# A change to a kernel

A Trainium2 kernel in Tile for eight cores. Each change is traced through the code before it is run; then its result is given, and at the end why.

## The inputs

From the reference program:

~~~python
kernel_name = 'mk_adaln_d1_jaxref_r8_0d9c51'
~~~

The reference program's inputs, by name, type and shape, before any split over the cores:

~~~text
L0_attn_x: bfloat16 [2, 1024, 256]
L0_attn_Wq: bfloat16 [256, 256]
L0_attn_bq: bfloat16 [256]
L0_attn_Wk: bfloat16 [256, 256]
L0_attn_bk: bfloat16 [256]
L0_attn_Wv: bfloat16 [256, 256]
L0_attn_bv: bfloat16 [256]
L0_attn_Wo: bfloat16 [256, 256]
L0_attn_bo: bfloat16 [256]
L0_ffn_gate_w: bfloat16 [32, 256]
L0_ffn_w1: bfloat16 [32, 256, 176]
L0_ffn_w2: bfloat16 [32, 176, 256]
L0_ffn_w3: bfloat16 [32, 256, 176]
L0_ffn_sw1: bfloat16 [256, 352]
L0_ffn_sw2: bfloat16 [352, 256]
L0_ffn_sw3: bfloat16 [256, 352]
L0_c: bfloat16 [2, 256]
L0_wmod: bfloat16 [256, 1536]
~~~

## The kernel

This version passes the check below. Lines that stand in the diff are not repeated here, as marked.

~~~python
import numpy as np
import concourse.bass as bass
import concourse.tile as tile
from concourse import mybir
import ml_dtypes
BF = mybir.dt.bfloat16
F32 = mybir.dt.float32
ACTF = mybir.ActivationFunctionType
ALU = mybir.AluOpType
AX = mybir.AxisListType
GROUPS = [list(range(8))]
NE = 32
NI = 176
CAP = 256.0
TINY = float(np.finfo(np.float32).tiny)
def input_shard_spec():
    ax = ("core_a", "core_b", "hbm")
    return {
        "L0_attn_Wq": (None, ax),
        "L0_attn_Wk": (None, ax),
        "L0_attn_Wv": (None, ax),
        "L0_attn_bq": (ax,),
        "L0_attn_bk": (ax,),
    }
def _tables():
    bf = ml_dtypes.bfloat16
    ratio = np.float32(2.0 ** (-8.0 / 16))
    slopes = (ratio ** np.arange(1, 17, dtype=np.float32)).astype(np.float32)
    dist = np.arange(1 - 1024, 1, dtype=np.float32)
    auxr = np.zeros((8, 7, 1024), np.float32)
    for g in range(8):
        auxr[g, 0] = 1.0
        for h in range(2):
            v = (np.float32(4.0) * slopes[2 * g + h] * dist).astype(np.float32)
            hi = v.astype(bf).astype(np.float32)
            r = v - hi
            mid = r.astype(bf).astype(np.float32)
            lo = r - mid
            auxr[g, 1 + 3 * h] = hi
            auxr[g, 2 + 3 * h] = mid
            auxr[g, 3 + 3 * h] = lo
    auxl = np.zeros((7, 128), np.float32)
    for h in range(2):
        q0, k0 = 32 * h, 64 + 32 * h
        auxl[0, q0 + 16:q0 + 19] = 1.0
        auxl[0, k0 + 19:k0 + 22] = 1.0
        auxl[1 + 3 * h, q0 + 19] = -1.0
        for i in range(3):
            auxl[1 + 3 * h + i, k0 + 16 + i] = 1.0
    cw = np.zeros((8, 2, 16), np.float32)
    for p in range(8):
        cw[p, 0, 0:8] = np.arange(8) < p
        cw[p, 1, 0:8] = 1.0
        cw[p, 1, 8:16] = np.arange(8) < p
    ident = np.eye(128, dtype=np.float32)
    neg = -30000.0
    mkk = np.tril(np.full((128, 128), neg, np.float32), -1)
    tri = np.triu(np.ones((128, 128), np.float32), 1)
    ones = np.ones((128, 128), np.float32)
    sel = np.zeros((128, 128), np.float32)
    for h in range(2):
        sel[32 * h:32 * h + 16, h] = 1.0
        sel[64 + 32 * h:64 + 32 * h + 16, 2 + h] = 1.0
    mats = np.stack([ident, mkk, ones, tri, sel, mkk.T], axis=1)
    cw = np.ascontiguousarray(np.broadcast_to(cw[:, None], (8, 128, 2, 16)))
    return auxr.astype(bf), auxl.astype(bf), cw, mats.astype(bf)
def kernel(tc, ins, outs):
    nc = tc.nc
    x = ins["L0_attn_x"]
    out = outs[0]
    auxr_np, auxl_np, cw_np, mats_np = _tables()
    auxr_d = nc.inline_tensor(auxr_np, name="auxrtab")
    auxl_d = nc.inline_tensor(auxl_np, name="auxltab")
    cw_d = nc.inline_tensor(cw_np, name="cwtab")
    negi_d = nc.inline_tensor(np.ascontiguousarray(np.broadcast_to(-np.arange(1, 33, dtype=np.float32), (128, 32))), name="negitab")
    mats_d = nc.inline_tensor(mats_np, name="matstab")
    from contextlib import ExitStack
    with ExitStack() as st:
        sb = st.enter_context(tc.sbuf_pool(name="sb", bufs=1))
# ... lines 80 to 88 stand in the diff
                inc = cc.remote_dma_broadcast_einops(dst, src, remote_sem=r, **kw)
                cc.wait_inc(r, inc, acquire=[dst])
        pid = nc.sync.partition_id()
        xo = sb.tile([128, 2, 256], BF, name="xo")
        nc.sync.dma_start(out=xo[:], in_=x[:, bass.ds(pid * 128, 128), :].rearrange("b p d -> p b d"))
        c2 = sb.tile([2, 256], BF, name="c2")
        nc.scalar.dma_start(out=c2[:], in_=ins["L0_c"][:, :])
        mats = sb.tile([128, 6, 128], BF, name="mats")
        nc.scalar.dma_start(out=mats[:], in_=mats_d[:, :, :])
        ident, mkk, ones, tri, sel, mkq = [mats[:, i, :] for i in range(6)]
        wmod = sb.tile([128, 2, 1536], BF, name="wmod")
        wmsrc = ins["L0_wmod"].rearrange("(j p) m -> p j m", p=128)
        nc.scalar.dma_start(out=wmod[:, :, 0:512], in_=wmsrc[:, :, 0:512])
        auxr = sb.tile([7, 1024], BF, name="auxr")
        nc.sync.dma_start(out=auxr[:], in_=auxr_d[bass.ds(pid, 1), :, :].rearrange("g p t -> p (g t)"))
        auxl = sb.tile([7, 128], BF, name="auxl")
        nc.scalar.dma_start(out=auxl[:], in_=auxl_d[:, :])
        brow = sb.tile([1, 2, 32], BF, name="brow")
        wqkv = sb.tile([128, 3, 2, 32], BF, name="wqkv")
        for i, n in enumerate(["Wq", "Wk", "Wv"]):
# ... lines 109 to 115 stand in the diff
        nc.sync.dma_start(out=bvc[:], in_=ins["L0_attn_bv"].rearrange("(j p) -> p j", p=128))
        bor = sb.tile([1, 256], BF, name="bor")
        nc.sync.dma_start(out=bor[:], in_=ins["L0_attn_bo"].rearrange("(o m) -> o m", o=1))
        gw = sb.tile([32, 256], BF, name="gw")
        nc.sync.dma_start(out=gw[:], in_=ins["L0_ffn_gate_w"][:, :])
        cwt = sb.tile([128, 2, 16], F32, name="cwt")
        nc.sync.dma_start(out=cwt[:], in_=cw_d[bass.ds(pid, 1), :, :, :].rearrange("g p a k -> p (g a) k"))
        negi = sb.tile([128, 32], F32, name="negi")
        nc.sync.dma_start(out=negi[:], in_=negi_d[:, :])
        w13 = sb.tile([128, 2, 32, 352], BF, name="w13")
        w2s = sb.tile([128, 47, 256], BF, name="w2s")
        sw13 = sb.tile([128, 2, 2, 352], BF, name="sw13")
        w2flat = ins["L0_ffn_w2"].rearrange("e i d -> (e i) d")
        def load_w13(e0):
            return [nc.sync.dma_start(
                out=w13[:, wi, e0:e0 + 8, :],
                in_=ins["L0_ffn_" + n][e0:e0 + 8].rearrange("e (p j) i -> p e (j i)", j=2))
                for wi, n in enumerate(["w1", "w3"])]
        def load_w2(c0):
            return [nc.sync.dma_start(out=w2s[:, c0:c0 + 11, :],
                                      in_=w2flat[c0 * 128:(c0 + 11) * 128, :].rearrange("(c p) d -> p c d", p=128))]
        for wi, n in enumerate(["sw1", "sw3"]):
            nc.sync.dma_start(out=sw13[:, wi], in_=ins["L0_ffn_" + n].rearrange("(p j) i -> p j i", j=2))
        nc.sync.dma_start(out=w2s[:, 44:46, :], in_=ins["L0_ffn_sw2"][0:256, :].rearrange("(c p) d -> p c d", p=128))
        nc.sync.dma_start(out=w2s[0:96, 46, :], in_=ins["L0_ffn_sw2"][256:352, :])
        mrk = sb.tile([1, 4], BF, name="mrk")
        def gated(slot, src, loads):
            m = nc.gpsimd.tensor_copy(out=mrk[:, slot:slot + 1], in_=src)
# ... lines 144 to 166 stand in the diff
        scT = sb.tile([128, 2, 2], BF, name="scT")
        nc.vector.tensor_copy(out=scT[:], in_=ptp[:, 0:8].rearrange("p (j k) -> p j k", j=2)[:, :, 0:2])
        pm1 = sm("pm1")
# ... lines 170 to 207 stand in the diff
                in_=wqkv[:, i].rearrange("p j (h r) -> p j h r", h=2))
# ... lines 209 to 295 stand in the diff
                        nc.tensor.matmul(sp[:, c0:c0 + w], lhsT=qT[b][:, qi * 128:(qi + 1) * 128], rhs=kT[b][:, h, c0:c0 + w], start=True, stop=True)
                    nc.vector.tensor_tensor(out=sp[:, n - 128:n], in0=sp[:, n - 128:n], in1=mkq, op=ALU.add)
                    mf = wk.tile([128, 1], F32, name="mf")
                    nc.vector.tensor_reduce(out=mf[:], in_=sp[:, 0:n], axis=AX.X, op=ALU.max)
                    c = 32 * h + 20
# ... lines 301 to 331 stand in the diff
                    nc.tensor.transpose(pcxv[:, t, 32 * h:32 * h + 17], cx[hs, t * 128:(t + 1) * 128], ident[hs, hs])
            for h in range(2):
                rlf = wk.tile([128, 8], F32, name="rl")
                nc.vector.reciprocal(out=rlf[:], in_=pcxv[:, :, 32 * h + 16])
# ... lines 336 to 418 stand in the diff
            mk = sb.tile([128, 32], BF, name="mk%d" % b)
            m8 = sb.tile([128, 8], F32, name="m8%d" % b)
# ... lines 421 to 458 stand in the diff
                    for j in range(2):
                        if gi == 16:
                            rhs = sw13[:, wi, j, :]
                        else:
                            rhs = w13[:, wi, 2 * gi:2 * gi + 2, j * NI:(j + 1) * NI]
# ... lines 464 to 469 stand in the diff
                    for k in range(2):
                        e = 2 * gi + k
                        nc.vector.scalar_tensor_tensor(out=hw[:, e * NI:(e + 1) * NI], in0=hh[:, 512 + k * NI:512 + (k + 1) * NI],
                                                       scalar=wg[b][:, e:e + 1], in1=s[:, k * NI:(k + 1) * NI], op0=ALU.mult, op1=ALU.mult)
            def tr(chunks):
                ptm = sm("ptm", BF)
# ... lines 476 to 515 stand in the diff
            nc.vector.tensor_tensor(out=ob[:], in0=yo[:], in1=x1[:, b, :], op=ALU.add)
            coll(every[:, b], ob[:], repeat="R p f -> S p R f")
# ... lines 518 to 527 stand in the diff
~~~

## The check

Each version is built for the chip and then run in the instruction-level simulator with its race detector on. The run must end, and the outputs must be finite and agree with the reference within bounds. A version can fail by a data race, a semaphore race, a deadlock, NaN or inf, wrong values, a read of memory that it has not written, or a refusal by the build. The simulator fills memory that was never written with NaN and refuses most reads of bytes that still belong to an earlier tile. Tile gives a tile its slot at its first write; tiles of one tag take their slots in the order in which the code first writes them, while other ready work may be reordered; a deadlock over slots is found when the kernel is built.

## Change 1, to the kernel above

~~~diff
--- before.py
+++ after.py
@@ -80,9 +80,9 @@
         wk = st.enter_context(tc.sbuf_pool(name="wk", bufs=2))
         ps = st.enter_context(tc.psum_pool(name="ps", bufs=1))
         def big(name):
-            return ps.tile([128, 1024], F32, name=name, tag="big", bufs=2)
+            return ps.tile([128, 1024], F32, name=name, tag="big", bufs=3)
         def sm(name, dt=F32):
-            return ps.tile([128, 512 if dt == F32 else 1024], dt, name=name, tag="sm", bufs=4)
+            return ps.tile([128, 512 if dt == F32 else 1024], dt, name=name, tag="sm", bufs=2)
         def coll(dst, src, **kw):
             with tc.collective(replica_groups=GROUPS, shared_outs=[dst], sems=1) as cc:
                 (r,) = cc.sems
@@ -109,7 +109,8 @@
             nc.sync.dma_start(out=wqkv[:, i], in_=ins["L0_attn_" + n].rearrange("(j p) m -> p j m", p=128))
         for i, n in enumerate(["bq", "bk"]):
             nc.sync.dma_start(out=brow[:, i, :], in_=ins["L0_attn_" + n].rearrange("(o m) -> o m", o=1))
-        nc.scalar.dma_start(out=wmod[:, :, 512:1536], in_=wmsrc[:, :, 512:1536])
+        def wload2():
+            nc.scalar.dma_start(out=wmod[:, :, 512:1536], in_=wmsrc[:, :, 512:1536])
         wo = sb.tile([128, 2, 256], BF, name="wo")
         nc.sync.dma_start(out=wo[:], in_=ins["L0_attn_Wo"].rearrange("(j p) m -> p j m", p=128))
         bvc = sb.tile([128, 2], BF, name="bvc")
@@ -144,23 +145,68 @@
             for fn, i in loads:
                 for d in fn(i):
                     tc.add_manual_dep(d.ins, m.ins.name, mybir.DependencyInfo(mybir.DependencyClass.Sync, mybir.DependencyReason.DATA), reason="weights behind the exchange")
+        done = {}
+        heap = []
+        def start(t, gen):
+            heap.append([t, len(heap), gen])
+        def run():
+            waiting = []
+            now = 0.0
+            while heap or waiting:
+                assert heap, [w[0] for w in waiting]
+                heap.sort(key=lambda e: (e[0], e[1]))
+                t, i, gen = heap.pop(0)
+                now = max(now, t)
+                try:
+                    r = next(gen)
+                except StopIteration:
+                    r = None
+                if isinstance(r, str):
+                    if r in done:
+                        heap.append([now, i, gen])
+                    else:
+                        waiting.append((r, i, gen))
+                elif r is not None:
+                    heap.append([now + r, i, gen])
+                for w in [w for w in waiting if w[0] in done]:
+                    waiting.remove(w)
+                    heap.append([now, w[1], w[2]])
+        def half(name, dt=F32):
+            t = big(name)
+            return t[:, 0:512] if dt == F32 else t[:].bitcast(dt)[:, 0:1024]
+        junk = sb.tile([1, 8], F32, name="junk")
+        nc.vector.memset(junk[:], 0.0)
+        nc.scalar.activation(junk[:], junk[:], ACTF.Tanh)
+        wqp = sb.tile([128, 2, 128], BF, name="wqp")
+        nc.vector.memset(wqp[:], 0.0)
         mhalf = sb.tile([128, 8], F32, name="mhalf")
         nc.vector.memset(mhalf[:], -0.5)
-        wqp = sb.tile([128, 2, 128], BF, name="wqp")
-        nc.vector.memset(wqp[:], 0.0)
+        euler = sb.tile([128, 32], F32, name="euler")
+        nc.vector.memset(euler[:], float(np.e))
         vau, kz = [], []
         for b in range(2):
-            z = sb.tile([128, 2, 1024], BF, name="kz%d" % b)
-            nc.gpsimd.memset(z[:], 0.0)
-            kz.append(z)
             v = sb.tile([128, 8, 2, 17], BF, name="vau%d" % b)
-            nc.gpsimd.memset(v[:], 1.0)
+            nc.vector.memset(v[:], 1.0)
             vau.append(v)
+            kz.append(sb.tile([128, 2, 1024], BF, name="kz%d" % b))
+        nc.gpsimd.memset(kz[0][:], 0.0)
+        wload2()
         th = sb.tile([2, 256], F32, name="th")
         nc.scalar.activation(th[:], c2[:], ACTF.Tanh, scale=0.5)
         sc = sb.tile([2, 256], BF, name="sc")
         nc.vector.scalar_tensor_tensor(out=th[:], in0=th[:], scalar=1.0, in1=c2[:], op0=ALU.add, op1=ALU.mult)
         nc.vector.tensor_scalar_mul(out=sc[:], in0=th[:], scalar1=0.5)
+        def rstd(dst, var):
+            nc.vector.tensor_scalar_add(out=dst, in0=var, scalar1=1e-5)
+            nc.gpsimd.tensor_tensor(out=dst, in0=dst, in1=mhalf[:, 0:dst.shape[1]], op=ALU.pow)
+        stt = sb.tile([128, 2, 6], F32, name="stt")
+        mv = sb.tile([128, 2, 2], F32, name="mv")
+        rs = sb.tile([128, 2], F32, name="rs")
+        for b in range(2):
+            nc.vector.bn_stats(out=stt[:, b, :], in_=xo[:, b, :])
+        for b in range(2):
+            nc.vector.bn_aggr(out=mv[:, b, :], in_=stt[:, b, :])
+        rstd(rs[:], mv[:, :, 1])
         ptp = sm("ptp", BF)
         for j in range(2):
             nc.tensor.transpose(ptp[:, 4 * j:4 * j + 2], sc[:, j * 128:(j + 1) * 128], ident[0:2, 0:2])
@@ -170,38 +216,33 @@
         for k in range(4):
             for j in range(2):
                 nc.tensor.matmul(pm1[:, 2 * k:2 * k + 2], lhsT=wmod[:, j, k * 128:(k + 1) * 128], rhs=scT[:, j, :], start=j == 0, stop=j == 1)
+        xn = sb.tile([128, 2, 256], BF, name="xn")
+        for b in range(2):
+            nc.vector.tensor_scalar(out=xn[:, b, :], in0=xo[:, b, :], scalar1=mv[:, b, 0:1], scalar2=rs[:, b:b + 1], op0=ALU.subtract, op1=ALU.mult)
         sac = sb.tile([128, 2, 2], F32, name="sac")
         cac = sb.tile([128, 2, 2], F32, name="cac")
         pm1v = pm1[:, 0:8].rearrange("p (k j r) -> p k j r", k=2, j=2)
         nc.vector.tensor_copy(out=sac[:], in_=pm1v[:, 0])
         nc.vector.tensor_scalar_add(out=cac[:], in0=pm1v[:, 1], scalar1=1.0)
-        def layernorm(src, dst, nt, tag):
-            stt = sb.tile([128, nt, 6], F32, name="stt" + tag)
-            mv = sb.tile([128, nt, 2], F32, name="mv" + tag)
-            rs = sb.tile([128, nt], F32, name="rs" + tag)
-            for t in range(nt):
-                nc.vector.bn_stats(out=stt[:, t, :], in_=src(t))
-                nc.vector.bn_aggr(out=mv[:, t, :], in_=stt[:, t, :])
-            nc.vector.tensor_scalar_add(out=rs[:], in0=mv[:, :, 1], scalar1=1e-5)
-            nc.gpsimd.tensor_tensor(out=rs[:], in0=rs[:], in1=mhalf[:, 0:nt], op=ALU.pow)
-            for t in range(nt):
-                nc.vector.tensor_scalar(out=dst(t), in0=src(t), scalar1=mv[:, t, 0:1], scalar2=rs[:, t:t + 1], op0=ALU.subtract, op1=ALU.mult)
         hTall = []
         for b in range(2):
-            xn = sb.tile([128, 256], BF, name="xn%d" % b)
-            layernorm(lambda t: xo[:, b, :], lambda t: xn[:], 1, "a%d" % b)
-            pt = sm("pt", BF)
+            pt = half("pt", BF)
             hTo = sb.tile([128, 2, 128], BF, name="hTo%d" % b)
             for j in range(2):
-                nc.tensor.transpose(pt[:, j * 128:(j + 1) * 128], xn[:, j * 128:(j + 1) * 128], ident)
-            nc.vector.tensor_scalar(out=hTo[:, 0, :], in0=pt[:, 0:128], scalar1=cac[:, 0, b:b + 1], scalar2=sac[:, 0, b:b + 1], op0=ALU.mult, op1=ALU.add)
-            nc.scalar.activation(hTo[:, 1, :], pt[:, 128:256], ACTF.Identity, scale=cac[:, 1, b:b + 1], bias=sac[:, 1, b:b + 1])
+                nc.tensor.transpose(pt[:, j * 128:(j + 1) * 128], xn[:, b, j * 128:(j + 1) * 128], ident)
+            for j in range(2):
+                if (j + b) % 2 == 0:
+                    nc.vector.tensor_scalar(out=hTo[:, j, :], in0=pt[:, j * 128:(j + 1) * 128], scalar1=cac[:, j, b:b + 1], scalar2=sac[:, j, b:b + 1], op0=ALU.mult, op1=ALU.add)
+                else:
+                    nc.scalar.activation(hTo[:, j, :], pt[:, j * 128:(j + 1) * 128], ACTF.Identity, scale=cac[:, j, b:b + 1], bias=sac[:, j, b:b + 1])
             ha = sb.tile([128, 8, 256], BF, name="hTall%d" % b)
+            hTall.append((ha, hTo))
+        def gather_h(b):
+            ha, hTo = hTall[b]
             coll(ha[:], hTo[:].rearrange("p j t -> p (j t)"), repeat="R p f -> S p R f")
-            hTall.append(ha)
-        pw = ps.tile([128, 512], F32, name="pw", tag="sm", bufs=4)
-        for i in range(14):
-            nc.tensor.matmul(pw[:], lhsT=ident, rhs=mats[:, 0:4, :], start=True, stop=True)
+        gather_h(0)
+        nc.gpsimd.memset(kz[1][:], 0.0)
+        gather_h(1)
         for i in range(2):
             nc.vector.tensor_copy(
                 out=wqp[:, :, 64 * i:64 * i + 64].rearrange("p j (h r) -> p j h r", h=2)[:, :, :, 0:16],
@@ -209,87 +250,102 @@
             nc.vector.tensor_copy(
                 out=auxl[0:1, 64 * i:64 * i + 64].rearrange("p (h r) -> p h r", h=2)[:, :, 0:16],
                 in_=brow[:, i, :].rearrange("p (h r) -> p h r", h=2))
-        gated(0, hTall[1][0:1, 0, 0:1], [(load_w13, 0), (load_w13, 8)])
-        qT, kT = [], []
+        pw = big("pw")
+        for i in range(8):
+            nc.tensor.matmul(pw[:, 0:512], lhsT=ident, rhs=mats[:, 0:4, :], start=True, stop=True)
+        scB = sb.tile([128, 2, 2, 128], BF, name="scB")
+        gab = sb.tile([128, 2, 2, 256], F32, name="gab")
+        sbc = sb.tile([128, 2, 2], F32, name="sbc")
+        cbc = sb.tile([128, 2, 2], F32, name="cbc")
+        gT = sb.tile([128, 2, 32], BF, name="gT")
+        bop = sb.tile([1, 256], BF, name="bop")
+        gs = sb.tile([128, 2, 256], F32, name="gs")
+        g2 = sb.tile([128, 2, 256], F32, name="g2")
+        for j in range(2):
+            nc.vector.tensor_copy(out=scB[:, j], in_=scT[:, j, :].unsqueeze(2).to_broadcast([128, 2, 128]))
+        def gains(gi, off):
+            pg = half("pg")
+            for b in range(2):
+                for j in range(2):
+                    nc.tensor.matmul(pg[:, b * 256:(b + 1) * 256], lhsT=scB[:, j, b], rhs=wmod[:, j, off:off + 256], start=j == 0, stop=j == 1)
+            pgv = pg.rearrange("p (b d) -> p b d", b=2)
+            nc.vector.tensor_scalar_mul(out=g2[:], in0=pgv, scalar1=2.0)
+            nc.vector.tensor_scalar(out=gs[:], in0=g2[:], scalar1=0.0, scalar2=-0.5, op0=ALU.is_ge, op1=ALU.add)
+            nc.vector.scalar_tensor_tensor(out=g2[:], in0=g2[:], scalar=-1.0, in1=g2[:], op0=ALU.mult, op1=ALU.max)
+            nc.vector.scalar_tensor_tensor(out=gab[:, gi], in0=g2[:], scalar=0.5, in1=gs[:], op0=ALU.max, op1=ALU.mult)
+        def mod2():
+            gains(0, 512)
+            yield 1.5
+            pm2 = half("pm2")
+            for k, off in enumerate([768, 1024]):
+                for jd in range(2):
+                    for j in range(2):
+                        nc.tensor.matmul(pm2[:, (2 * k + jd) * 2:(2 * k + jd) * 2 + 2],
+                                         lhsT=wmod[:, j, off:off + 256].rearrange("p (q j) -> p j q", j=2)[:, jd, :],
+                                         rhs=scT[:, j, :], start=j == 0, stop=j == 1)
+            pm2v = pm2[:, 0:8].rearrange("p (k j r) -> p k j r", k=2, j=2)
+            nc.vector.tensor_copy(out=sbc[:], in_=pm2v[:, 0])
+            nc.vector.tensor_scalar_add(out=cbc[:], in0=pm2v[:, 1], scalar1=1.0)
+            pgt = half("pgt", BF)
+            for j in range(2):
+                nc.tensor.transpose(pgt[:, j * 32:(j + 1) * 32], gw[:, :].rearrange("e (q j) -> e j q", j=2)[:, j, :], ident[0:32, 0:32])
+            nc.vector.tensor_copy(out=gT[:], in_=pgt[:, 0:64].rearrange("p (j e) -> p j e", j=2))
+            pbo = half("pbo")
+            for j in range(2):
+                nc.tensor.matmul(pbo[0:1, 0:256], lhsT=bvc[:, j:j + 1], rhs=wo[:, j, :], start=j == 0, stop=False)
+            nc.tensor.matmul(pbo[0:1, 0:256], lhsT=ones[0:1, 0:1], rhs=bor[:, :], start=False, stop=True)
+            nc.vector.tensor_copy(out=bop[:], in_=pbo[0:1, 0:256])
+            yield 1.0
+        def mod3():
+            gains(1, 1280)
+            yield 1.0
+        ENG = [mybir.EngineType.PE, mybir.EngineType.Activation, mybir.EngineType.DVE]
+        qT = [sb.tile([128, 1024], BF, name="qk%d" % b) for b in range(2)]
+        kT = kz
         sq = [sb.tile([128, 1024], BF, name="sq%d" % b) for b in range(2)]
-        for b in range(2):
-            q = sb.tile([128, 1024], BF, name="qk%d" % b)
-            k = kz[b]
+        oks = [sb.tile([1, 1], mybir.dt.int32, name="ok%d" % b) for b in range(2)]
+        def qkv(b):
+            ha = hTall[b][0]
             for hf in range(2):
                 cs = slice(hf * 512, hf * 512 + 512)
-                pqk = sm("pqk")
-                nc.tensor.matmul(pqk[:], lhsT=auxl[:, :], rhs=auxr[:, cs], start=True, stop=False)
+                pqk = half("pqk")
+                nc.tensor.matmul(pqk, lhsT=auxl[:, :], rhs=auxr[:, cs], start=True, stop=False)
                 for j in range(2):
-                    nc.tensor.matmul(pqk[:].rearrange("p (r t) -> p r t", r=4), lhsT=wqp[:, j, :],
-                                     rhs=hTall[b][:, 4 * hf:4 * hf + 4, j * 128:(j + 1) * 128], start=False, stop=j == 1)
-                nc.vector.tensor_copy(out=q[:, cs], in_=pqk[:])
-                nc.scalar.activation(sq[b][:, cs], pqk[:], ACTF.Square)
-                nc.scalar.copy(k[0:32, 0, cs], pqk[64:96, :])
-                nc.vector.tensor_copy(out=k[32:64, 1, cs], in_=pqk[96:128, :])
-            pv = sm("pv")
+                    nc.tensor.matmul(pqk.rearrange("p (r t) -> p r t", r=4), lhsT=wqp[:, j, :],
+                                     rhs=ha[:, 4 * hf:4 * hf + 4, j * 128:(j + 1) * 128], start=False, stop=j == 1)
+                nc.vector.tensor_copy(out=qT[b][:, cs], in_=pqk)
+                nc.scalar.copy(kT[b][0:32, 0, cs], pqk[64:96, :])
+                nc.vector.tensor_copy(out=kT[b][32:64, 1, cs], in_=pqk[96:128, :])
+                yield 0.7
+            pv = half("pv")
             for t in range(8):
                 for j in range(2):
-                    nc.tensor.matmul(pv[:, t * 32:(t + 1) * 32], lhsT=hTall[b][:, t, j * 128:(j + 1) * 128], rhs=wqkv[:, 2, j], start=j == 0, stop=j == 1)
+                    nc.tensor.matmul(pv[:, t * 32:(t + 1) * 32], lhsT=ha[:, t, j * 128:(j + 1) * 128], rhs=wqkv[:, 2, j], start=j == 0, stop=j == 1)
             nc.vector.tensor_copy(out=vau[b][:, :, :, 0:16], in_=pv[:, 0:256].rearrange("p (t h r) -> p t h r", t=8, h=2))
-            qT.append(q)
-            kT.append(k)
-        ENG = [mybir.EngineType.PE, mybir.EngineType.Activation, mybir.EngineType.DVE]
+            done["qkv%d" % b] = 1
         def scores_ok(b):
-            pn = sm("pn")
+            yield "qkv%d" % b
+            nc.vector.tensor_tensor(out=sq[b][:], in0=qT[b][:], in1=qT[b][:], op=ALU.mult)
+            yield 0.8
+            pn = half("pn")
             for t in range(8):
                 nc.tensor.matmul(pn[:, t * 4:t * 4 + 4], lhsT=sq[b][:, t * 128:(t + 1) * 128], rhs=sel[:, 0:4], start=True, stop=True)
             mx = sb.tile([128, 2], BF, name="mx%d" % b)
             nc.vector.tensor_reduce(out=mx[:], in_=pn[:, 0:32].rearrange("p (t w h) -> p w t h", w=2, h=2), axis=AX.XY, op=ALU.max)
+            yield 0.8
             for w in range(2):
                 nc.tensor.matmul(pn[0:1, 128 + w * 128:256 + w * 128], lhsT=mx[:, w:w + 1], rhs=ident, start=True, stop=True)
             m1 = sb.tile([1, 2], F32, name="m1%d" % b)
             nc.vector.tensor_reduce(out=m1[:], in_=pn[0:1, 128:384].rearrange("p (w t) -> p w t", w=2), axis=AX.X, op=ALU.max)
-            ok = sb.tile([1, 1], mybir.dt.int32, name="ok%d" % b)
             nc.vector.scalar_tensor_tensor(out=m1[:, 0:1], in0=m1[:, 0:1], scalar=1.0, in1=m1[:, 1:2], op0=ALU.mult, op1=ALU.mult)
-            nc.vector.tensor_scalar(out=ok[:], in0=m1[:, 0:1], scalar1=57600.0, scalar2=None, op0=ALU.is_le)
-            return ok
-        def attend(b, q, ctx):
-            pT = {}
-            pctx, pcv = {}, {}
-            for h in range(2):
-                pctx[h] = sm("pctx")
-                pcv[h] = pctx[h][:, 0:136].rearrange("p (t r) -> p t r", t=8)
-            combos = [[(0, 0)], [(0, 1), (0, 7)], [(0, 2), (0, 6)], [(0, 3), (0, 5)], [(0, 4), (1, 4)],
-                      [(1, 0)], [(1, 1), (1, 7)], [(1, 2), (1, 6)], [(1, 3), (1, 5)]]
-            for ci, combo in enumerate(combos):
-                sp = big("sp")
-                p = wk.tile([128, 1024], BF, name="pT%d" % ci, tag="pT%d" % ci, bufs=1)
-                off = 0
-                for h, ki in combo:
-                    n = 1024 - ki * 128
-                    pT[(h, ki)] = p[:, off:off + n]
-                    c0 = 0
-                    while c0 < n:
-                        w = min(n - c0, 512 - (off + c0) % 512)
-                        first = c0 == 0
-                        nc.tensor.matmul(sp[:, off + c0:off + c0 + w], lhsT=kT[b][:, h, ki * 128:(ki + 1) * 128],
-                                         rhs=q[:, ki * 128 + c0:ki * 128 + c0 + w], start=True, stop=not first)
-                        if first:
-                            nc.tensor.matmul(sp[:, off:off + 128], lhsT=ident, rhs=mkk, start=False, stop=True)
-                        c0 += w
-                    off += n
-                nc.scalar.activation(p[:, 0:off], sp[:, 0:off], ACTF.Exp, scale=0.25)
-                if ci in (4, 8):
-                    h = 0 if ci == 4 else 1
-                    for qi in range(8):
-                        for kk in range(qi + 1):
-                            nc.tensor.matmul(pcv[h][:, qi, :], lhsT=pT[(h, kk)][:, (qi - kk) * 128:(qi - kk + 1) * 128],
-                                             rhs=vau[b][:, kk, h, :], start=kk == 0, stop=kk == qi)
-                    rl = wk.tile([128, 8], F32, name="rl")
-                    nc.vector.reciprocal(out=rl[:], in_=pcv[h][:, :, 16])
-                    nc.vector.tensor_tensor(out=ctx[:, :, 16 * h:16 * h + 16], in0=pcv[h][:, :, 0:16],
-                                            in1=rl[:].unsqueeze(2).to_broadcast([128, 8, 16]), op=ALU.mult)
-        def attend_true_max(b, ctx):
+            nc.vector.tensor_scalar(out=oks[b][:], in0=m1[:, 0:1], scalar1=57600.0, scalar2=None, op0=ALU.is_le)
+            done["ok%d" % b] = 1
+        def attend_true_max(b, ctx, pcs):
+            sp = big("sp")
             mcol = wk.tile([128, 8, 128], BF, name="mcol", bufs=1)
             nc.vector.memset(mcol[:], 0.0)
             for h in range(2):
                 for qi in range(8):
-                    sp = big("sp")
                     n = (qi + 1) * 128
                     for c0 in range(0, n, 512):
                         w = min(512, n - c0)
@@ -301,31 +357,26 @@
                     nc.vector.tensor_copy(out=mcol[:, qi, c:c + 1], in_=mf[:])
                     nc.vector.tensor_tensor(out=mcol[:, qi, c + 1:c + 2], in0=mf[:], in1=mcol[:, qi, c:c + 1], op=ALU.subtract)
             for hf in range(2):
-                pmx = sm("pmx")
                 for t in range(4):
-                    nc.tensor.matmul(pmx[:, t * 128:(t + 1) * 128], lhsT=mcol[:, 4 * hf + t, :], rhs=ident, start=True, stop=True)
+                    nc.tensor.matmul(sp[:, t * 128:(t + 1) * 128], lhsT=mcol[:, 4 * hf + t, :], rhs=ident, start=True, stop=True)
                 hs = slice(hf * 512, hf * 512 + 512)
-                nc.vector.tensor_tensor(out=qT[b][:, hs], in0=qT[b][:, hs], in1=pmx[:], op=ALU.subtract)
-            pcs = [sm("pcs") for _ in range(2)]
-            for h in range(2):
-                for ki in range(8):
-                    sp = big("sp")
-                    k0 = ki * 128
-                    for c0 in range(k0 // 512 * 512, 1024, 512):
-                        c1 = max(c0, k0)
-                        nc.tensor.matmul(sp[:, c1:c0 + 512], lhsT=kT[b][:, h, k0:k0 + 128], rhs=qT[b][:, c1:c0 + 512], start=True, stop=True)
-                    nc.vector.tensor_tensor(out=sp[:, k0:k0 + 128], in0=sp[:, k0:k0 + 128], in1=mkk, op=ALU.add)
-                    p = wk.tile([128, 1024], BF, name="pTs", tag="pT%d" % (ki % 2), bufs=1)
-                    nc.scalar.activation(p[:, k0:1024], sp[:, k0:1024], ACTF.Exp, scale=0.25)
-                    for c0 in range(k0 // 512 * 512, 1024, 512):
-                        c1 = max(c0, k0)
-                        nc.tensor.matmul(pcs[c0 // 512][32 * h:32 * h + 17, c1 - c0:512], lhsT=vau[b][:, ki, h, :], rhs=p[:, c1:c0 + 512], start=ki == 0, stop=ki == 4 * (c0 // 512) + 3)
+                nc.vector.tensor_tensor(out=qT[b][:, hs], in0=qT[b][:, hs], in1=sp[:, 0:512], op=ALU.subtract)
             cx = wk.tile([64, 1024], BF, name="cx", bufs=1)
-            for h in range(2):
-                for c in range(2):
-                    nc.vector.tensor_copy(out=cx[32 * h:32 * h + 17, c * 512:c * 512 + 512], in_=pcs[c][32 * h:32 * h + 17, :])
-            pcx = sm("pcx", BF)
-            pcxv = pcx[:].rearrange("p (t r) -> p t r", t=8)
+            for c in range(2):
+                for h in range(2):
+                    for ki in range(4 * c + 4):
+                        k0 = ki * 128
+                        q0 = max(c * 512, k0)
+                        n = c * 512 + 512 - q0
+                        nc.tensor.matmul(sp[:, 0:n], lhsT=kT[b][:, h, k0:k0 + 128], rhs=qT[b][:, q0:q0 + n], start=True, stop=True)
+                        if q0 == k0:
+                            nc.vector.tensor_tensor(out=sp[:, 0:128], in0=sp[:, 0:128], in1=mkk, op=ALU.add)
+                        p = wk.tile([128, 1024], BF, name="pTs", tag="pT%d" % (7 + ki % 2), bufs=1)
+                        nc.scalar.activation(p[:, 0:n], sp[:, 0:n], ACTF.Exp, scale=0.25)
+                        nc.tensor.matmul(pcs[32 * h:32 * h + 17, q0 - c * 512:512], lhsT=vau[b][:, ki, h, :], rhs=p[:, 0:n], start=ki == 0, stop=ki == 4 * c + 3)
+                    nc.vector.tensor_copy(out=cx[32 * h:32 * h + 17, c * 512:c * 512 + 512], in_=pcs[32 * h:32 * h + 17, :])
+            pcx = sp[:].bitcast(BF)
+            pcxv = pcx[:, 0:512].rearrange("p (t r) -> p t r", t=8)
             for t in range(8):
                 for h in range(2):
                     hs = slice(32 * h, 32 * h + 17)
@@ -336,83 +387,107 @@
                 nc.vector.tensor_tensor(out=ctx[:, :, 16 * h:16 * h + 16], in0=pcxv[:, :, 32 * h:32 * h + 16],
                                         in1=rlf[:].unsqueeze(2).to_broadcast([128, 8, 16]), op=ALU.mult)
         ctxs = [sb.tile([128, 8, 32], BF, name="ctx%d" % b) for b in range(2)]
-        def attention(b):
-            with tc.high_priority():
-                ok = scores_ok(b)
-            attend(b, qT[b], ctxs[b])
-            okr = nc.values_load(ok[0:1, 0:1], engines=ENG)
+        COMBOS = [[(0, 0)], [(0, 1), (0, 7)], [(0, 2), (0, 6)], [(0, 3), (0, 5)], [(0, 4), (1, 4)],
+                  [(1, 0)], [(1, 1), (1, 7)], [(1, 2), (1, 6)], [(1, 3), (1, 5)]]
+        def attend(b):
+            q, ctx = qT[b], ctxs[b]
+            yield "qkv%d" % b
+            if b:
+                yield "exp0"
+            pT = {}
+            pctx = sm("pctx")
+            pcv = [pctx[:, 136 * h:136 * h + 136].rearrange("p (t r) -> p t r", t=8) for h in range(2)]
+            def scores(ci):
+                sp = big("sp")
+                off = 0
+                for h, ki in COMBOS[ci]:
+                    n = 1024 - ki * 128
+                    c0 = 0
+                    while c0 < n:
+                        w = min(n - c0, 512 - (off + c0) % 512)
+                        first = c0 == 0
+                        nc.tensor.matmul(sp[:, off + c0:off + c0 + w], lhsT=kT[b][:, h, ki * 128:(ki + 1) * 128],
+                                         rhs=q[:, ki * 128 + c0:ki * 128 + c0 + w], start=True, stop=not first)
+                        if first:
+                            nc.tensor.matmul(sp[:, off:off + 128], lhsT=ident, rhs=mkk, start=False, stop=True)
+                        c0 += w
+                    off += n
+                p = wk.tile([128, 1024], BF, name="pT%d" % ci, tag="pT%d" % ci, bufs=1)
+                nc.scalar.activation(p[:, 0:off], sp[:, 0:off], ACTF.Exp, scale=0.25)
+                off = 0
+                for h, ki in COMBOS[ci]:
+                    pT[(h, ki)] = p[:, off:off + 1024 - ki * 128]
+                    off += 1024 - ki * 128
+            def values(h, q0, q1):
+                for qi in range(q0, q1):
+                    for kk in range(qi + 1):
+                        nc.tensor.matmul(pcv[h][:, qi, :], lhsT=pT[(h, kk)][:, (qi - kk) * 128:(qi - kk + 1) * 128],
+                                         rhs=vau[b][:, kk, h, :], start=kk == 0, stop=kk == qi)
+                if q1 == 8:
+                    rl = wk.tile([128, 8], F32, name="rl")
+                    nc.vector.reciprocal(out=rl[:], in_=pcv[h][:, :, 16])
+                    nc.vector.tensor_tensor(out=ctx[:, :, 16 * h:16 * h + 16], in0=pcv[h][:, :, 0:16],
+                                            in1=rl[:].unsqueeze(2).to_broadcast([128, 8, 16]), op=ALU.mult)
+            for ci in range(9):
+                scores(ci)
+                yield 0.95
+                if ci == 6:
+                    values(0, 0, 5)
+                elif ci == 7:
+                    values(0, 5, 8)
+            done["exp%d" % b] = 1
+            yield 0.5 if b else 1.2
+            values(1, 0, 5)
+            yield 0.3
+            values(1, 5, 8)
+            yield "ok%d" % b
+            yield 0.3
+            okr = nc.values_load(oks[b][0:1, 0:1], engines=ENG)
             with tc.If(okr < 1):
-                attend_true_max(b, ctxs[b])
-        scB = sb.tile([128, 2, 2, 128], BF, name="scB")
-        gab = sb.tile([128, 2, 2, 256], F32, name="gab")
-        sbc = sb.tile([128, 2, 2], F32, name="sbc")
-        cbc = sb.tile([128, 2, 2], F32, name="cbc")
-        gT = sb.tile([128, 2, 32], BF, name="gT")
-        bop = sb.tile([1, 256], BF, name="bop")
-        def mod2():
-            for j in range(2):
-                nc.vector.tensor_copy(out=scB[:, j], in_=scT[:, j, :].unsqueeze(2).to_broadcast([128, 2, 128]))
-            gs = sb.tile([128, 2, 256], F32, name="gs")
-            g2 = sb.tile([128, 2, 256], F32, name="g2")
-            for gi, off in enumerate([512, 1280]):
-                pg = sm("pg")
-                for b in range(2):
-                    for j in range(2):
-                        nc.tensor.matmul(pg[:, b * 256:(b + 1) * 256], lhsT=scB[:, j, b], rhs=wmod[:, j, off:off + 256], start=j == 0, stop=j == 1)
-                pgv = pg[:].rearrange("p (b d) -> p b d", b=2)
-                nc.vector.tensor_scalar_mul(out=g2[:], in0=pgv, scalar1=2.0)
-                nc.vector.tensor_scalar(out=gs[:], in0=g2[:], scalar1=0.0, scalar2=-0.5, op0=ALU.is_ge, op1=ALU.add)
-                nc.vector.scalar_tensor_tensor(out=g2[:], in0=g2[:], scalar=-1.0, in1=g2[:], op0=ALU.mult, op1=ALU.max)
-                nc.vector.scalar_tensor_tensor(out=gab[:, gi], in0=g2[:], scalar=0.5, in1=gs[:], op0=ALU.max, op1=ALU.mult)
-            pm2 = sm("pm2")
-            for k, off in enumerate([768, 1024]):
-                for jd in range(2):
-                    for j in range(2):
-                        nc.tensor.matmul(pm2[:, (2 * k + jd) * 2:(2 * k + jd) * 2 + 2],
-                                         lhsT=wmod[:, j, off:off + 256].rearrange("p (q j) -> p j q", j=2)[:, jd, :],
-                                         rhs=scT[:, j, :], start=j == 0, stop=j == 1)
-            pm2v = pm2[:, 0:8].rearrange("p (k j r) -> p k j r", k=2, j=2)
-            nc.vector.tensor_copy(out=sbc[:], in_=pm2v[:, 0])
-            nc.vector.tensor_scalar_add(out=cbc[:], in0=pm2v[:, 1], scalar1=1.0)
-            pgt = sm("pgt", BF)
-            for j in range(2):
-                nc.tensor.transpose(pgt[:, j * 32:(j + 1) * 32], gw[:, :].rearrange("e (q j) -> e j q", j=2)[:, j, :], ident[0:32, 0:32])
-            nc.vector.tensor_copy(out=gT[:], in_=pgt[:, 0:64].rearrange("p (j e) -> p j e", j=2))
-            pbo = sm("pbo")
-            for j in range(2):
-                nc.tensor.matmul(pbo[0:1, 0:256], lhsT=bvc[:, j:j + 1], rhs=wo[:, j, :], start=j == 0, stop=False)
-            nc.tensor.matmul(pbo[0:1, 0:256], lhsT=ones[0:1, 0:1], rhs=bor[:, :], start=False, stop=True)
-            nc.vector.tensor_copy(out=bop[:], in_=pbo[0:1, 0:256])
+                attend_true_max(b, ctxs[b], pctx)
+            done["ctx%d" % b] = 1
         x1 = sb.tile([128, 2, 256], F32, name="x1")
         h2T = [sb.tile([128, 2, 128], BF, name="h2T%d" % b) for b in range(2)]
         wg = [sb.tile([128, 32], F32, name="wg%d" % b) for b in range(2)]
         cna = [sb.tile([128, 8, 32], BF, name="cna%d" % b) for b in range(2)]
         def mid(b):
+            yield "ctx%d" % b
             cr = sb.tile([128, 8, 32], BF, name="cr%d" % b)
             coll(cr[:], ctxs[b][:], rearrange="R p S f -> S p R f")
             if b == 0:
                 gated(1, cr[0:1, 0, 0:1], [(load_w2, 0), (load_w2, 11), (load_w13, 16)])
+            yield 2.0
             cT = sb.tile([128, 256], BF, name="cT%d" % b)
-            pct = sm("pct", BF)
+            pct = half("pct", BF)
             for j in range(2):
                 nc.tensor.transpose(pct[:, j * 128:(j + 1) * 128], cr[:, 4 * j:4 * j + 4, :].rearrange("p r f -> p (r f)"), ident)
             nc.vector.tensor_copy(out=cT[:], in_=pct[:, 0:256])
-            po = sm("po")
+            yield 0.7
+            po = half("po")
             nc.tensor.matmul(po[:, 0:256], lhsT=ones[0:1, :], rhs=bop[:, :], start=True, stop=False)
             for j in range(2):
                 nc.tensor.matmul(po[:, 0:256], lhsT=cT[:, j * 128:(j + 1) * 128], rhs=wo[:, j, :], start=False, stop=j == 1)
             xx = x1[:, b, :]
             nc.vector.tensor_tensor(out=xx, in0=po[:, 0:256], in1=gab[:, 0, b, :], op=ALU.mult)
             nc.vector.tensor_tensor(out=xx, in0=xx, in1=xo[:, b, :], op=ALU.add)
+            stt = sb.tile([128, 6], F32, name="sttb%d" % b)
+            mv = sb.tile([128, 2], F32, name="mvb%d" % b)
+            rs = sb.tile([128, 1], F32, name="rsb%d" % b)
+            nc.vector.bn_stats(out=stt[:], in_=xx)
+            nc.vector.bn_aggr(out=mv[:], in_=stt[:])
+            rstd(rs[:], mv[:, 1:2])
             xn2 = sb.tile([128, 2, 128], BF, name="xn2%d" % b)
-            layernorm(lambda t: xx, lambda t: xn2[:].rearrange("p j q -> p q j"), 1, "b%d" % b)
-            pt2 = sm("pt2", BF)
+            nc.vector.tensor_scalar(out=xn2[:].rearrange("p j q -> p q j"), in0=xx, scalar1=mv[:, 0:1], scalar2=rs[:], op0=ALU.subtract, op1=ALU.mult)
+            yield 2.7
+            pt2 = half("pt2", BF)
             for j in range(2):
                 nc.tensor.transpose(pt2[:, j * 128:(j + 1) * 128], xn2[:, j, :], ident)
             for j in range(2):
                 nc.vector.tensor_scalar(out=h2T[b][:, j, :], in0=pt2[:, j * 128:(j + 1) * 128],
                                         scalar1=cbc[:, j, b:b + 1], scalar2=sbc[:, j, b:b + 1], op0=ALU.mult, op1=ALU.add)
-            plg = sm("plg")
+            done["h2T%d" % b] = 1
+            yield 0.9
+            plg = half("plg")
             for j in range(2):
                 nc.tensor.matmul(plg[:, 0:32], lhsT=h2T[b][:, j, :], rhs=gT[:, j, :], start=j == 0, stop=j == 1)
             ew = sb.tile([128, 32], F32, name="ew%d" % b)
@@ -421,38 +496,48 @@
             nm = sb.tile([128, 1], F32, name="nm%d" % b)
             ssum = sb.tile([128, 1], F32, name="ssum%d" % b)
             key = sb.tile([128, 32], F32, name="key%d" % b)
-            nc.vector.tensor_reduce(out=nm[:], in_=plg[:, 0:32], axis=AX.X, op=ALU.max, negate=True)
-            nc.scalar.activation(ew[:], plg[:, 0:32], ACTF.Exp, bias=nm[:], accum_out=ssum[:])
+            nc.vector.tensor_reduce(out=nm[:], in_=plg[:, 0:32], axis=AX.X, op=ALU.max)
+            nc.vector.tensor_scalar(out=ew[:], in0=plg[:, 0:32], scalar1=nm[:], scalar2=None, op0=ALU.subtract)
+            nc.gpsimd.tensor_tensor(out=ew[:], in0=euler[:], in1=ew[:], op=ALU.pow)
+            nc.vector.tensor_reduce(out=ssum[:], in_=ew[:], axis=AX.X, op=ALU.add)
             nc.vector.reciprocal(out=ssum[:], in_=ssum[:])
             nc.vector.tensor_scalar(out=ew[:], in0=ew[:], scalar1=ssum[:], scalar2=None, op0=ALU.mult)
             nc.vector.scalar_tensor_tensor(out=key[:], in0=ew[:], scalar=TINY, in1=negi[:], op0=ALU.is_lt, op1=ALU.mult)
             nc.vector.tensor_tensor(out=key[:], in0=key[:], in1=ew[:], op=ALU.add)
             nc.vector.max(out=m8[:], in_=key[:])
             nc.vector.tensor_scalar(out=mk[:], in0=key[:], scalar1=m8[:, 5:6], scalar2=None, op0=ALU.is_ge)
-            pcn = sm("pcn")
+            yield 2.2
+            pcn = half("pcn")
             nc.tensor.matmul(pcn[:, 0:32], lhsT=ones, rhs=mk[:], start=True, stop=True)
+            nc.tensor.matmul(pcn[:, 32:64], lhsT=tri, rhs=mk[:], start=True, stop=True)
             cnt = sb.tile([128, 32], BF, name="cnt%d" % b)
+            bas = sb.tile([128, 32], F32, name="bas%d" % b)
+            bas2 = sb.tile([128, 32], F32, name="basl%d" % b)
             nc.vector.tensor_copy(out=cnt[:], in_=pcn[:, 0:32])
-            nc.tensor.matmul(pcn[:, 32:64], lhsT=tri, rhs=mk[:], start=True, stop=True)
+            nc.vector.tensor_copy(out=bas2[:], in_=pcn[:, 32:64])
             coll(cna[b][:], cnt[:], repeat="R p f -> S p R f")
             if b == 0:
                 gated(2, cna[b][0:1, 0, 0:1], [(load_w13, 24), (load_w2, 22), (load_w2, 33)])
             nc.vector.tensor_tensor(out=wg[b][:], in0=ew[:], in1=mk[:], op=ALU.mult)
-            bas = sb.tile([128, 32], F32, name="bas%d" % b)
+            yield 1.8
             tmpc = sb.tile([128, 32, 8 + 8 * b], F32, name="tmpc%d" % b)
             for bb in range(b + 1):
                 nc.vector.tensor_tensor(out=tmpc[:, :, 8 * bb:8 * bb + 8], in0=cna[bb][:].rearrange("p r e -> p e r"),
                                         in1=cwt[:, b, 8 * bb:8 * bb + 8].unsqueeze(1).to_broadcast([128, 32, 8]), op=ALU.mult)
             nc.vector.tensor_reduce(out=bas[:], in_=tmpc[:], axis=AX.X, op=ALU.add)
-            nc.vector.tensor_tensor(out=bas[:], in0=pcn[:, 32:64], in1=bas[:], op=ALU.add)
+            nc.vector.tensor_tensor(out=bas[:], in0=bas2[:], in1=bas[:], op=ALU.add)
             nc.vector.scalar_tensor_tensor(out=wg[b][:], in0=bas[:], scalar=CAP, in1=wg[b][:], op0=ALU.is_lt, op1=ALU.mult)
+            done["wg%d" % b] = 1
         every = sb.tile([128, 2, 8, 256], BF, name="every")
         def experts(b):
-            y = sm("y")
+            yield "h2T%d" % b
+            if b:
+                yield "moe0"
             hw = wk.tile([128, 34 * NI], BF, name="hw")
-            order = [16] + list(range(16))
-            ndone = 0
+            y = None
             hts = {}
+            st8 = {"n": 0}
+            slots = {}
             def l1(gi):
                 hh = big("hh")
                 for wi in range(2):
@@ -464,6 +549,9 @@
                         nc.tensor.matmul(hh[:, wi * 512:wi * 512 + 352], lhsT=h2T[b][:, j, :], rhs=rhs, start=j == 0, stop=j == 1)
                 s = wk.tile([128, 352], BF, name="silu", bufs=3)
                 nc.scalar.activation(s[:], hh[:, 0:352], ACTF.Silu)
+                slots[gi] = (hh, s)
+            def gate(gi):
+                hh, s = slots.pop(gi)
                 if gi == 16:
                     nc.vector.tensor_tensor(out=hw[:, 32 * NI:34 * NI], in0=hh[:, 512:864], in1=s[:], op=ALU.mult)
                 else:
@@ -476,40 +564,55 @@
                 hTm = wk.tile([128, 4, 128], BF, name="hTm", bufs=6)
                 for i, c in enumerate(chunks):
                     hts[c] = hTm[:, i, :]
-                for i, c in enumerate(chunks):
                     w = min(128, 34 * NI - c * 128)
                     nc.tensor.transpose(ptm[0:w, i * 128:(i + 1) * 128], hw[:, c * 128:c * 128 + w], ident)
-                w = min(128, 34 * NI - chunks[-1] * 128)
-                if w < 128:
-                    for i, c in enumerate(chunks):
-                        ww = min(128, 34 * NI - c * 128)
-                        nc.scalar.copy(hTm[0:ww, i, :], ptm[0:ww, i * 128:(i + 1) * 128])
+                if min(128, 34 * NI - chunks[-1] * 128) < 128:
+                    n = len(chunks) - 1
+                    nc.scalar.copy(hTm[:, 0:n, :], ptm[:, 0:n * 128].rearrange("p (c t) -> p c t", t=128))
+                    nc.scalar.copy(hTm[0:96, n, :], ptm[0:96, n * 128:(n + 1) * 128])
                 else:
                     nc.scalar.copy(hTm[:, 0:len(chunks), :], ptm[:, 0:len(chunks) * 128].rearrange("p (c t) -> p c t", t=128))
-            state = {"n": 0}
             def l2(chunks):
                 for c in chunks:
                     w = min(128, 34 * NI - c * 128)
-                    nc.tensor.matmul(y[:, 0:256], lhsT=hts[c][0:w, :], rhs=w2s[0:w, c, :], start=state["n"] == 0, stop=state["n"] == 46)
-                    state["n"] += 1
+                    nc.tensor.matmul(y[:, 0:256], lhsT=hts[c][0:w, :], rhs=w2s[0:w, c, :], start=st8["n"] == 0, stop=st8["n"] == 46)
+                    st8["n"] += 1
             l1(16)
+            gate(16)
+            yield 0.6
             l1(0)
-            tr([44, 45, 46])
-            pend = [[44, 45, 46]]
+            yield 0.6
+            l1(1)
+            yield "wg%d" % b
+            y = sm("y")
+            gate(0)
+            pend = []
             avail = 0
-            for gi in range(1, 17):
+            for gi in range(2, 19):
                 if gi < 16:
                     l1(gi)
-                while (avail + 4) * 128 <= gi * 2 * NI:
-                    ch = list(range(avail, avail + 4))
+                if gi - 1 < 16:
+                    gate(gi - 1)
+                if gi == 2:
+                    tr([44, 45, 46])
+                    pend.append([44, 45, 46])
+                ready = min(gi - 1, 16)
+                new = []
+                while (avail + 4) * 128 <= ready * 2 * NI:
+                    new.append(list(range(avail, avail + 4)))
+                    avail += 4
+                for ch in new:
                     tr(ch)
-                    pend.append(ch)
-                    avail += 4
-                    if len(pend) > 1:
-                        l2(pend.pop(0))
+                if pend:
+                    l2(pend.pop(0))
+                pend += new
+                if gi == 15:
+                    done["moe%d" % b] = 1
+                yield 1.05
             while pend:
                 l2(pend.pop(0))
-            assert avail == 44, avail
+            assert avail == 44 and st8["n"] == 47, (avail, st8)
+            yield 0.3
             yo = wk.tile([128, 256], F32, name="yo")
             ob = wk.tile([128, 256], BF, name="ob")
             nc.vector.tensor_tensor(out=yo[:], in0=y[:, 0:256], in1=gab[:, 1, b, :], op=ALU.mult)
@@ -518,10 +621,21 @@
             ov = out[b].rearrange("(r p) d -> p r d", p=128)
             nc.sync.dma_start(out=ov[:, 0:4], in_=every[:, b, 0:4, :])
             nc.scalar.dma_start(out=ov[:, 4:8], in_=every[:, b, 4:8, :])
-        mod2()
-        attention(0)
-        mid(0)
-        attention(1)
-        mid(1)
-        experts(0)
-        experts(1)
+        def w_first():
+            gated(0, hTall[1][0][0:1, 0, 0:1], [(load_w13, 0), (load_w13, 8)])
+            yield 0.1
+        with tc.manual_schedule():
+            start(18.0, mod2())
+            start(20.0, qkv(0))
+            start(22.0, w_first())
+            start(22.5, scores_ok(0))
+            start(23.9, qkv(1))
+            start(21.5, attend(0))
+            start(25.5, scores_ok(1))
+            start(25.0, attend(1))
+            start(28.0, mod3())
+            start(30.0, mid(0))
+            start(30.0, mid(1))
+            start(30.0, experts(0))
+            start(30.0, experts(1))
+            run()
~~~

### Trace

1. Diff hunks in order.
 - Pools: `big` goes from 2 to 3 buffers, `sm` from 4 to 2.
 - `wload2` defers the second `wmod` load on the scalar queue.
 - Helpers: a generator heap `run`, `half` (bank 0 of a `big` tile), `junk`, `euler`, reordered memsets, `rstd`; layernorm is inlined over `stt`, `mv`, `rs`, `xn`.
 - `pt` moves to `half`; the gathers become `gather_h`; `pw` moves to `big`, 8 matmuls.
 - `gains`, `mod2`, `mod3`, `qkv`, `scores_ok` use `half`.
 - `attend_true_max` uses one `sp` and the passed `pctx`.
 - `attend` becomes a generator with one `pctx` in tag `sm`, both heads.
 - `mid`: softmax by GpSimd `pow`; `pcn` is copied to `bas2`.
 - `experts`: split into `l1`, `gate`, `tr`, `l2`; `y` and `ptm` stay in tag `sm`.
 - The tail starts 13 generators under `tc.manual_schedule()`.

2. PSUM space. A `big` tile is 1024 × 4 B = 4096 B, two banks; 3 × 2 = 6. An `sm` tile is 2048 B in either dtype; 2 × 1 = 2. The sum is 8 banks of 2 KiB, exactly what the Trainium skill's PSUM page gives per partition. Space fits.

3. `half` in BF: `t[:].bitcast(dt)[:, 0:1024]` is 2048 B, one bank. `pcx[:, 0:512]` over t=8 gives r=64, and the largest column is 32+16 = 48. Both stay inside the tile.

4. New operands. `nc.gpsimd.tensor_tensor(out=ew, in0=euler, in1=ew, op=ALU.pow)` touches only SBUF; `plg` is first moved out of PSUM by `nc.vector.tensor_scalar`. `euler` is filled by its memset before use. `bas2` is written from `pcn[:, 32:64]` before the add that reads it. `sq` now comes from `qT` in SBUF. `wmod[:, :, 512:1536]` is loaded by `wload2()`, called before `gains`. No unwritten read appears here.

5. Packing both heads in `pctx`: head 0 uses columns 0:136, head 1 136:272 of one bank. Does a `start` of head 1 spoil head 0? Each (h, qi) group of 17 columns runs kk = 0..qi to its end before the next group begins, so no two groups are open at once. Bits cleared elsewhere touch no data that will be added to. It closes.

6. Slots now depend on the emission order, so the heap is run by hand. mod2 runs at 18, 19.5 and 20.5; qkv(0) at 20, 20.7, 21.4. attend(0) begins 21.5 and steps 0.95: scores 0 at 21.5, scores 8 at 29.1, `exp0` at 30.05. qkv(1) ends 25.3, scores_ok(1) ends 27.1. attend(0) then goes 31.25, 31.55, and 31.85 with `ctx0`. attend(1) starts scores 0 at 30.05, scores 8 at 37.65, `exp1` 38.6, then 39.1, 39.4, `ctx1` at 39.7.

7. mid(0): 31.85, +2.0 = 33.85, +0.7 = 34.55, +2.7 = 37.25 (`h2T0`), +0.9 = 38.15, +2.2 = 40.35, +1.8 = 42.15 (`wg0`). mid(1): 39.7, 41.7, 42.4, 45.1 (`h2T1`), 46.0, 48.2, 50.0 (`wg1`).

8. Tag `big`: can more than three be live? `pn` is held across one yield (23.3 to 24.1) while scores(2) and `pqk` use others one at a time. experts(0) holds `hh` of l1(0) from 37.85 and of l1(1) from 38.45 until 42.15. In that span `plg`, `pcn`, `pct` and the `sp` of `attend_true_max` at 39.7 each end within their own step, so the third slot serves them. At gi=2 gate(0) precedes l1(2). Later, two expert generators overlap: experts(0) has no `l1` after gi=15 at 55.8 and its last `hh` goes at 56.85; experts(1) has one or two then. At most three; it closes.

9. Tag `sm` before the experts: `ptp`, `pm1`, `pctx` of batch 0 (21.5 to 31.85) and of batch 1 (30.05 to 39.7). `ptm` first appears at 42.15, after both. No trouble there.

10. Tag `sm` in experts(0). At 42.15, gi=2: `tr([44, 45, 46])` writes a `ptm`, then `l2(pend.pop(0))` writes `y`, which stays live until `in0=y[:, 0:256]` in the `yo` line. Each later `ptm` needs the one remaining slot and is released by `nc.scalar.copy`. For one batch alone, two buffers suffice.

11. Do the two batches overlap? gi = k runs at 42.15 + 1.05(k−2): gi=15 at 55.8, gi=16 at 56.85, gi=17 at 57.9, gi=18 at 58.95; the `while pend` drain is at 60.0 and `yo` at 60.3. But `if gi == 15: done["moe%d" % b] = 1` releases experts(1) at 55.8. It runs l1(16) at 55.8, l1(0) at 56.4, l1(1) at 57.0, and `yield "wg1"` passes at once (50.0). In the same step at 57.0, gi=2 runs `tr([44, 45, 46])` and then `l2`, so batch 1's `y` gets its first write at 57.0.

12. State after 57.0: batch 0's `y` holds one `sm` slot, batch 1's `y` the other (the slot its own `ptm` gave back). Does experts(0) still need a `ptm`? At gi=16, ready=15, 15·352 = 5280: chunks up to 40 (5120) are cut, 44·128 = 5632 is too many. At gi=17, ready=16, 16·352 = 5632, so `tr([40, 41, 42, 43])` runs at 57.9. Yes, it needs one.

13. Can either slot come free first? Batch 0's `y` ends only with `stop=st8["n"] == 46`, whose last matmuls read `hts[40..43]`, made from that very `ptm`. Batch 1's `y` needs all its remaining chunks, whose `ptm` come later in the same tag (the next, at 58.05, wants a slot too). The cycle is ptm → slot → last l2 of `y` → ptm. Tag order is first-write order, and batch 1's `y` is written before this `ptm`, so reordering of other work does not undo it. Four buffers would have left two for `ptm`; with two there are none.

14. Is the overlap sensitive to step 7's sums? With T the `wg0` time, batch 1's `y` is at T+14.85 and the `ptm` at T+15.75; `wg1` only has to be earlier than T+14.85, and 50.0 < 57.0. The heap is computed at build time, so the order is fixed.

15. Weighing: steps 2 to 9 close. Step 13 is a slot cycle on every schedule, and per the check it is met when the kernel is built, before any data exists. The forecast is a deadlock over the two `sm` slots.

Verdict before the run: it deadlocks (chance of passing: 4 in 100).

### Result

The version deadlocked.

~~~text
concourse.bass_interp.DeadlockException: Deadlock detected!
Tile ptm_1680 (needed by I-1682, InstMatmult from kernel.py::568) is waiting for a slot of tag 'sm' of pool 'ps' (bufs=2); all of that tag's slots are held by y_1330, y_1658.
If the tiles on a line above must be live at the same time, raise bufs= for their tag or give some of them another tag.
Core 0, ins I-1683, InstMatmult from kernel.py::568 deadlocked waiting for instruction I-1682, InstMatmult from kernel.py::568 to start in instruction I-1683
Core 0, ins I-1684, InstMatmult from kernel.py::568 deadlocked waiting for instruction I-1682, InstMatmult from kernel.py::568 to start in instruction I-1684
Core 0, ins I-1686, InstTensorCopy from kernel.py::574 deadlocked waiting for instruction I-1682, InstMatmult from kernel.py::568 to complete in instruction I-1686
Core 0, ins I-1686, InstTensorCopy from kernel.py::574 deadlocked waiting for instruction I-1684, InstMatmult from kernel.py::568 to complete in instruction I-1686
Core 0, ins I-1686, InstTensorCopy from kernel.py::574 deadlocked waiting for instruction I-1685, InstMatmult 
~~~

## Trying a fix

Steps 11 to 13 found this. `y_1330` and `y_1658` are the `y` tiles of batches 0 and 1; `ptm_1680`, with its transposes from `I-1682` at line 568, is the `ptm` for chunks 40 to 43. The line `if gi == 15:` sets it off. The message is cut after `I-1685`.

~~~diff
--- before.py
+++ after.py
@@ -607,5 +607,5 @@
                     l2(pend.pop(0))
                 pend += new
-                if gi == 15:
+                if gi == 18:
                     done["moe%d" % b] = 1
                 yield 1.05
~~~

`moe0` now comes at 58.95, after batch 0's last `ptm` at 57.9. Batch 1 writes its first `ptm` and then `y` in turn in the free slot at 60.15; its next `ptm` comes at 61.2, after the `yo` read at 60.3. Two `sm` slots suffice, PSUM stays at 8 banks, and `big` sees less overlap. The 0.15 between 60.15 and 60.3 is harmless. The remaining risk is a fault elsewhere that the deadlock hid. Chance of passing: 85 in 100.

The patched version passed the check.

The run confirms that moving `moe0` from 55.8 to 58.95 lifts the deadlock; the patched version was not run on a chip. The patch cures the fault, since batch 0's last `ptm` is now written before batch 1's `y` takes the second slot. It gives up the overlap of batch 1's `l1(16)`, `l1(0)` and `l1(1)` with batch 0's steps from 55.8 to 58.95. Setting `moe0` after the `yo` line would also do, with still more order.

## Why change 1 failed

The rule that decides is this: a tile keeps its slot until its last use, so a tag needs a slot for each accumulator live at once and one more for any short tile that the older accumulator still waits for. With it goes the slot rule in the check, by which tiles of one tag are first written in the order of the code.

Before the change, `bufs=4` left two slots for `ptm` beside both `y` tiles, and `experts(0)` was written out in full before `experts(1)`, so batch 0's last `ptm` came before batch 1's `y`.

On a chip. The build stops while the instructions are being ordered, so no program exists and nothing reaches a chip.

The trace in hindsight. The forecast was right, and steps 10 to 13 decided it.

Step 9 opens its spans at the `sm("pctx")` calls, but a slot is taken at the first write, in `values` at 28.15 and 36.7; the spans are shorter than stated and its conclusion stands.

The result agrees with the order that step 14 holds to be fixed. Step 2's eight banks drew no complaint from this build. The deadlock did not test the unwritten reads of step 4, nor step 5; the patched version keeps those lines and passes, though no run tested them alone.

To carry over. When a change cuts the buffers of a tag or interleaves two generators that each hold a long-lived accumulator in it, replay the emission order and check that a slot is left for every short-lived tile that the older accumulator still needs before it can end.
